# Graph attention and graph convolution layers with residual normalisation

A Trainium2 kernel in raw Bass, and a series of changes to it. Each change is traced through the code, then its result is given.

The kernel builds an edge-count matrix and attention logits, runs eight attention heads for each half of the nodes, then a second attention stage and a graph convolution. In `attention_heads` each matrix except those of the denominator product is split into a high and a low part, and `split_products` sums three matmuls per pair in PSUM. For each head the tensor engine forms the denominators and `y`, then walks the twelve entries of `STEPS`: a "B" step computes a hidden block from `yh` and `yl`, and a "C" step adds it into banks 0 to 5. Meanwhile the scalar, vector and gpsimd engines apply the activations, make the low parts and build the next head's weights. Counting semaphores, several with a starting count, order the engines and the reuse of the two- to four-slot buffers.

## The inputs

The reference program's inputs, by name, type and shape:

~~~text
x: float32 [1024, 768]
src: int32 [16384]
dst: int32 [16384]
L0_gnn_W1: float32 [768, 6144]
L0_gnn_a_src1: float32 [8, 768]
L0_gnn_a_dst1: float32 [8, 768]
L0_gnn_b1: float32 [6144]
L0_gnn_W2: float32 [6144, 768]
L0_gnn_a_src2: float32 [1, 768]
L0_gnn_a_dst2: float32 [1, 768]
L0_gnn_b2: float32 [768]
L1_gnn_W1: float32 [768, 768]
L1_gnn_b1: float32 [768]
L1_gnn_W2: float32 [768, 768]
L1_gnn_b2: float32 [768]
~~~

## The kernel

This version passes the check below. Parts that the changes do not touch are left out, as marked.

~~~python
import concourse.bass as bass
from concourse import mybir
from contextlib import ExitStack
F32 = mybir.dt.float32
F32R = mybir.dt.float32r
BF16 = mybir.dt.bfloat16
F16 = mybir.dt.float16
I16 = mybir.dt.int16
I32 = mybir.dt.int32
ALU = mybir.AluOpType
ACT = mybir.ActivationFunctionType
AX = mybir.AxisListType
P = 128
N = 1024
NB = N // P
D = 768
FB = D // P
HC = D // 2
H = 8
E = 16384
ET = E // P
HALF = N // 2
HNB = HALF // P
LN_EPS = 1e-5
DEN_EPS = 1e-16
SLOPE = 0.2
NOT_LINKED = -1e30
LOWEST = -3.0e38
SBUF_FROM = 16512
SBUF_TO = 229344
def split_products(nc, out, stationary, moving, first, last, grouped=True):
    (sh, sl), (mh, ml) = stationary, moving
    nc.tensor.matmul(out, sh, mh, start=first, stop=False, skip_group_check=not grouped)
    nc.tensor.matmul(out, sh, ml, start=False, stop=False, skip_group_check=not grouped)
    return nc.tensor.matmul(out, sl, mh, start=False, stop=last, skip_group_check=not grouped)
def gnn_resnorm(nc, x, src, dst, gat_w1, gat_a_src1, gat_a_dst1, gat_b1, gat_w2, gat_a_src2, gat_a_dst2, gat_b2,
# ... lines 37 to 39 left out
    def sem(name):
        held.append(nc.alloc_semaphore(name=name))
        return held[-1]
    def end_of_stage():
        nc.clear_and_free_semaphores(held)
        held.clear()
        nc.all_engine_barrier()
    with ctx:
        place = [SBUF_FROM]
        def sb(name, shape, dt, at=place):
            size = 2 if dt in (BF16, F16, I16) else 4
            for n in shape[1:]:
                size *= n
# ... lines 53 to 66 left out
        FREE = place[0]
        banks = [ctx.enter_context(nc.psum_tensor(f"bank{i}", [P, 512], F32)) for i in range(8)]
        logits_d = nc.dram_tensor("logits_scratch", [2 * H, N], F32, kind="Internal").ap()
        expo_d = nc.dram_tensor("expo_scratch", [2 * H, N], F32, kind="Internal").ap()
        logits2_d = nc.dram_tensor("logits2_scratch", [NB, P], F32, kind="Internal").ap()
        expo2_d = nc.dram_tensor("expo2_scratch", [2, NB, P], F32, kind="Internal").ap()
        dinv_d = nc.dram_tensor("dinv_scratch", [NB, P], F32, kind="Internal").ap()
        mask_d = nc.dram_tensor("mask_scratch", [P, NB * N], BF16, kind="Internal").ap()
        h2_d = nc.dram_tensor("h2_scratch", [N, D], F32, kind="Internal").ap()
        g_d = nc.dram_tensor("g_scratch", [N, D], F32, kind="Internal").ap()
        x1_d = nc.dram_tensor("x1_scratch", [N, D], F32, kind="Internal").ap()
# ... lines 78 to 85 left out
def graph_and_logits(nc, ctx, sb, sem, FREE, banks, t):
# ... lines 87 to 144 left out
    with nc.Block() as block:
# ... lines 146 to 165 left out
            def load_row(h, i):
                sp.dma_start(row_bc[i][:, :], logits_d[bass.ds(h * 2, 1), :].rearrange("a n -> (a n)").partition_broadcast(P)).then_inc(row_in[i], 16)
# ... lines 168 to 182 left out
        @block.gpsimd
        def _(pool):
            nc.gpsimd.memset(ident[:, :], 0.0).then_inc(const_g, 1)
            nc.gpsimd.iota(node_i[:, :], pattern=[[1, N]], base=0, channel_multiplier=0).then_inc(const_g, 1)
            nc.gpsimd.iota(quad_i[:, :], pattern=[[1, ET // 4], [0, 4]], base=0, channel_multiplier=0).then_inc(const_g, 1)
            nc.gpsimd.iota(block_i[:, :], pattern=[[P, NB]], base=0, channel_multiplier=0).then_inc(const_g, 1)
            pool.wait_ge(const_g, 4)
            nc.gpsimd.affine_select(out=ident[:, :], in_=ident[:, :], compare_op=ALU.not_equal, fill=1.0, base=0,
                                    pattern=[[-1, P]], channel_multiplier=1).then_inc(const_g, 1)
        @block.vector
        def _(dve):
# ... lines 194 to 207 left out
            nc.vector.tensor_reduce(span[:, 0:1], edge_f[:, 1, :], AX.X, ALU.min).then_inc(span_done, 1)
            nc.vector.tensor_reduce(span[:, 1:2], edge_f[:, 1, :], AX.X, ALU.max).then_inc(span_done, 1)
            dve.wait_ge(span_done, 2)
            nc.vector.tensor_scalar(touch[:, 0, :], block_f[:, :], span[:, 0:1], float(-P), ALU.subtract, ALU.is_gt).then_inc(span_done, 1)
# ... lines 212 to 221 left out
            dve.wait_ge(range_done, 2)
            nc.vector.tensor_reduce(range_f[0:NB, 0:1], touchT[0:NB, 0, :], AX.X, ALU.max).then_inc(range_done, 1)
            nc.vector.tensor_reduce(range_f[0:NB, 1:2], touchT[0:NB, 1, :], AX.X, ALU.max).then_inc(range_done, 1)
            dve.wait_ge(range_done, 4)
            nc.vector.tensor_scalar(range_f[0:NB, 0:1], range_f[0:NB, 0:1], 1.0, -1.0, ALU.max, ALU.mult).then_inc(range_done, 1)
            dve.wait_ge(range_done, 5)
            nc.vector.tensor_scalar(range_f[0:NB, 2:3], range_f[0:NB, 0:1], float(ET // 4), None, ALU.add).then_inc(range_done, 1)
            dve.wait_ge(range_done, 6)
            nc.vector.tensor_tensor(range_f[0:NB, 3:4], range_f[0:NB, 1:2], range_f[0:NB, 2:3], ALU.subtract).then_inc(range_done, 1)
            dve.wait_ge(range_done, 7)
            nc.vector.tensor_scalar(range_f[0:NB, 3:4], range_f[0:NB, 3:4], 1.0, None, ALU.max).then_inc(range_done, 1)
            dve.wait_ge(range_done, 8)
            nc.vector.tensor_copy(range_i[0:NB, :], range_f[0:NB, 2:4]).then_inc(range_done, 1)
# ... lines 235 to 253 left out
            nc.vector.tensor_scalar(deg[:, :], deg[:, :], 1.0, None, ALU.add).then_inc(deg_step, 1)
            dve.sem_inc(v_sum, 2)
            with dve.Fori(0, H // 2) as pair:
                for i in range(2):
# ... lines 258 to 273 left out
            for h in range(H):
                dve.wait_ge(row_in[h % 2], 16 * (h // 2 + 1))
                for b in range(NB):
                    if h * NB + b >= 2:
                        dve.wait_ge(top_sum, h * NB + b - 1)
                    nc.vector.tensor_tensor_reduce(out=junk[b % 2][:, :], in0=mask[:, b, :], in1=row_bc[h % 2][:, :], scale=1.0, scalar=LOWEST,
                                                   op0=ALU.add, op1=ALU.max, accum_out=top[:, h, b:b + 1]).then_inc(top_sum, 1)
            dve.wait_ge(top_sum, H * NB)
            nc.vector.tensor_tensor(top[:, :, :], top[:, :, :], by_head[:, 1, :, :], ALU.add).then_inc(expo_step, 1)
            dve.wait_ge(expo_step, 1)
            nc.vector.scalar_tensor_tensor(out=top[:, :, :], in0=top[:, :, :], scalar=SLOPE, in1=top[:, :, :], op0=ALU.mult, op1=ALU.max).then_inc(expo_step, 1)
            dve.wait_ge(expo_step, 2)
            nc.vector.tensor_tensor(expo[:, :, 0, :].rearrange("p b h -> p h b"), by_head[:, 1, :, :], top[:, :, :], ALU.subtract).then_inc(expo_step, 1)
# ... lines 287 to 289 left out
        def _(act):
            for g in range(2 * FB):
                f, hf = g // 2, g % 2
                act.wait_ge(xT_full, g + 1)
                nc.scalar.copy(xT[:, f, hf * 512:(hf + 1) * 512], banks[4 + g % 2][:, :]).then_inc(xT_done, 1)
            act.wait_ge(bT_full, 2)
            nc.scalar.copy(bias1[:, :], banks[7][:, 0:H * FB]).then_inc(bT_done, 1)
            nc.scalar.copy(gcn_bias1[:, :], banks[7][:, P:P + FB]).then_inc(bT_done, 1)
            def turn_out(b):
                act.wait_ge(turned_full, b + 1)
                for i in range(2):
                    nc.scalar.copy(countT[:, 4 * i:4 * i + 4, b * P:(b + 1) * P],
                                   banks[4 + i][:, :].rearrange("p (s d) -> p s d", s=4)).then_inc(turned_out, 1)
            for b in range(NB):
                act.wait_ge(count_full, b + 1)
                if b >= 2:
                    act.wait_ge(turned_full, b - 1)
                    act.wait_ge(mask_done, b - 1)
                for i in range(2):
                    nc.scalar.activation(count[b % 2][:, i * 512:(i + 1) * 512], banks[2 * (b % 2) + i][:, :], ACT.Copy,
                                         accum_out=deg_parts[:, b, i:i + 1]).then_inc(count_out, 1)
                if b >= 1:
                    turn_out(b - 1)
            turn_out(NB - 1)
            act.wait_ge(deg_step, 2)
            nc.scalar.activation(deg[:, :], deg[:, :], ACT.Sqrt).then_inc(root_done, 1)
            for i in range(2):
                act.wait_ge(logitT_full, i + 1)
                nc.scalar.copy(logitT[:, i * 512:(i + 1) * 512], banks[i][0:2 * H, :]).then_inc(logitT_done, 1)
            act.wait_ge(dinvT_full, 1)
            nc.scalar.copy(dinvT[:, :], banks[7][0:NB, 0:P]).then_inc(dinvT_done, 1)
            act.wait_ge(expo_full, 1)
            for i in range(2):
                nc.scalar.copy(expoT[:, i * 512:(i + 1) * 512], banks[i][0:2 * H, :]).then_inc(expoT_done, 1)
        @block.tensor
        def _(pe):
# ... lines 326 to 343 left out
            def turn(b):
                pe.wait_ge(count_out, 2 * b + 2)
                if b == 0:
                    pe.wait_ge(xT_done, 2 * FB)
                else:
                    pe.wait_ge(turned_out, 2 * b)
                for s in range(NB):
# ... lines 351 to 384 left out
            last.then_inc(logit_full, 1)
            pe.wait_ge(dinv_done, 1)
            pe.wait_ge(bT_done, 2)
            nc.tensor.transpose(banks[7][0:NB, 0:P], dinv[:, :], ident[:, :]).then_inc(dinvT_full, 1)
            pe.wait_ge(expo_step, 4)
            for b in range(NB):
                last = nc.tensor.transpose(banks[b // 4][0:2 * H, (b % 4) * P:(b % 4 + 1) * P], expo[:, b, :, :].rearrange("p k h -> p (k h)"), ident[:, :])
            last.then_inc(expo_full, 1)
STEPS = [("B", 0), ("B", 1)] + [s for k in range(2, FB) for s in (("C", k - 2), ("B", k))] + [("C", FB - 2), ("C", FB - 1)]
AT = {s: n for n, s in enumerate(STEPS)}
NS = len(STEPS)
RAW, PARTS = 3, 4
def attention_heads(nc, ctx, sb, sem, FREE, banks, half, t):
    x, countT, ident, ones, zero_r = t["x"], t["countT"], t["ident"], t["ones"], t["zero_r"]
    src_logit, src_logit02, bias1, expo_d = t["src_logit"], t["src_logit02"], t["bias1"], t["expo_d"]
    gat_w1, gat_w2 = t["gat_w1"], t["gat_w2"]
    n = f"_{half}"
    at = [FREE]
    xh = sb("xh" + n, [P, NB, D], F32R, at)
    xl = sb("xl" + n, [P, NB, D], F32R, at)
    ph = sb("ph" + n, [P, NB, HALF], F32R, at)
    pl = sb("pl" + n, [P, NB, HALF], F32R, at)
    yh = sb("yh" + n, [P, FB, HALF], F32R, at)
    yl = sb("yl" + n, [P, FB, HALF], F32R, at)
    hh = sb("hh" + n, [P, 3, HALF], F32R, at)
    hl = sb("hl" + n, [P, 3, HALF], F32R, at)
    wh = sb("wh" + n, [P, PARTS, D], F32R, at)
    wl = sb("wl" + n, [P, PARTS, D], F32R, at)
    wr = sb("wr" + n, [P, RAW, D], F32, at)
    xraw = nc.alloc_sbuf_tensor_at("xraw" + n, [P, NB, D], F32, offset=at[0] - 4 * D * (2 * PARTS + RAW))
    expo_bc = sb("expo_bc" + n, [P, 2, HALF], F32, at)
    e1 = sb("e1" + n, [P, 2, HALF], F32, at)
    e2 = sb("e2" + n, [P, 2, HALF], F32, at)
    pf = sb("pf" + n, [P, 2, HALF], F32, at)
    psum_rows = sb("psum_rows" + n, [P, HALF], F32, at)
    rden = sb("rden" + n, [P, HALF], F32, at)
    yf = sb("yf" + n, [P, 2, HALF], F32, at)
    he = sb("he" + n, [P, 2, HALF], F32, at)
    hr = sb("hr" + n, [P, 2, HALF], F32, at)
    x_in = sem("hx_in" + n)
    x_hi, x_lo = sem("x_hi" + n), sem("x_lo" + n)
    expo_in = sem("expo_in" + n)
    w_in = [sem(f"w_in{i}" + n) for i in range(RAW)]
    w_hi = sem("w_hi" + n)
    w_lo = sem("w_lo" + n)
    w_used = sem("w_used" + n)
    e_done = sem("e_done" + n)
    e_max = sem("e_max" + n)
    p_full = sem("p_full" + n)
    p_hi, p_lo = sem("p_hi" + n), sem("p_lo" + n)
    p_sum = sem("p_sum" + n)
    den_full, den_out, rden_done = sem("den_full" + n), sem("den_out" + n), sem("rden_done" + n)
    y_full = sem("y_full" + n)
    y_out, y_hi = sem("y_out" + n), sem("y_hi" + n)
    y_lo = sem("y_lo" + n)
    h_out = sem("h_out" + n)
    h_sum, h_hi = sem("h_sum" + n), sem("h_hi" + n)
    h_lo = sem("h_lo" + n)
    with nc.Block() as block:
        @block.sync
        def _(sp):
            def load_exponents(h):
                for k in range(2):
                    sp.dma_start(expo_bc[:, k, :], expo_d[bass.ds(h + k * H, 1), half * HALF:(half + 1) * HALF].rearrange("a n -> (a n)").partition_broadcast(P)).then_inc(expo_in, 16)
            def head(h, build_next):
                if build_next:
                    sp.wait_ge(e_done, h * 8 + 8)
                    load_exponents(h + 1)
                for s, (kind, k) in enumerate(STEPS):
                    i = s % RAW
                    sp.wait_ge(w_lo, h * NS + (s + 1))
                    if kind == "B":
                        sp.dma_start(wr[:, i, :].rearrange("p (f c) -> p f c", f=FB),
                                     gat_w1[:, bass.ds(h * D + k * P, P)].rearrange("(f p) c -> p f c", p=P)).then_inc(w_in[i], 16)
                    else:
                        sp.dma_start(wr[:, i, :], gat_w2[bass.ds(h * D + k * P, P), :]).then_inc(w_in[i], 16)
            sp.dma_start(xraw[:, :, :], x.rearrange("(b p) f -> p b f", p=P)).then_inc(x_in, 16)
            load_exponents(0)
            with sp.Fori(0, H - 1) as h:
                head(h, True)
            head(H - 1, False)
        @block.gpsimd
        def _(pool):
            pool.sem_inc(p_sum, 1)
            def sum_rows(v):
                for i in range(1, NB):
                    pool.wait_ge(p_full, v * 8 + (i + 3))
                    if i >= 2:
                        pool.wait_ge(p_sum, v * 7 + i)
                    before = pf[:, 0, :] if i == 1 else psum_rows[:, :]
                    nc.gpsimd.tensor_tensor(psum_rows[:, :], before, pf[:, i % 2, :], ALU.add).then_inc(p_sum, 1)
            sum_rows(0)
            with pool.Fori(0, H - 1) as h:
                pool.wait_ge(den_full, h + 1)
                sum_rows(h + 1)
        @block.scalar
        def _(act):
            def exponentials(v, i):
                if i == 0:
                    act.wait_ge(expo_in, v * 32 + 32)
                act.wait_ge(p_full, v * 8 + (i + 1))
                nc.scalar.activation(e1[:, i % 2, :], expo_bc[:, 0, :], ACT.Exp, bias=src_logit[:, bass.ds(v, 1), i])
                nc.scalar.activation(e2[:, i % 2, :], expo_bc[:, 1, :], ACT.Exp, bias=src_logit02[:, bass.ds(v, 1), i]).then_inc(e_done, 1)
            def weight_high(v, i):
                act.wait_ge(p_full, v * 8 + (i + 3))
                nc.scalar.copy(ph[:, i, :], pf[:, i % 2, :]).then_inc(p_hi, 1)
            def chunk_high(h, s):
                act.wait_ge(w_in[s % RAW], h * (NS // RAW * 16) + (s // RAW + 1) * 16)
                act.wait_ge(w_used, h * NS + (s + 1))
                nc.scalar.copy(wh[:, s % PARTS, :], wr[:, s % RAW, :]).then_inc(w_hi, 1)
            def build_first():
                for i in range(NB + 1):
                    if i < NB:
                        exponentials(0, i)
                    if i >= 1:
                        weight_high(0, i - 1)
            def head(h, build_next):
                for f in range(FB):
                    if f < PARTS:
                        chunk_high(h, f)
                    act.wait_ge(y_out, h * FB + (f + 1))
                    nc.scalar.copy(yh[:, f, :], yf[:, f % 2, :]).then_inc(y_hi, 1)
                if build_next:
                    act.wait_ge(y_full, h * FB + FB)
                for s, (kind, k) in enumerate(STEPS):
                    if build_next and s < NB:
                        exponentials(h + 1, s)
                    if kind == "B":
                        act.wait_ge(w_used, h * NS + (s + 1 + PARTS))
                        act.wait_ge(h_lo, h * FB + (k + 1))
                        b = bias1[:, bass.ds(h * FB + k, 1)]
                        nc.scalar.activation(he[:, k % 2, :], banks[6 + (k + 1) % 2][:, :], ACT.Exp, bias=b)
                        nc.scalar.activation(hr[:, k % 2, :], banks[6 + (k + 1) % 2][:, :], ACT.Relu, bias=b).then_inc(h_out, 1)
                    if build_next and 1 <= s < NB + 1:
                        weight_high(h + 1, s - 1)
                    if s + PARTS < NS:
                        chunk_high(h, s + PARTS)
            act.wait_ge(x_in, 16)
            for i in range(NB):
                nc.scalar.copy(xh[:, i, :], xraw[:, i, :]).then_inc(x_hi, 1)
            act.wait_ge(x_lo, NB)
            act.sem_inc(h_out, 2)
            build_first()
            with act.Fori(0, H - 1) as h:
                head(h, True)
            head(H - 1, False)
        @block.vector
        def _(dve):
            def weight_products(v, i):
                dve.wait_ge(e_done, v * 8 + (i + 1))
                nc.vector.tensor_tensor(e1[:, i % 2, :], e1[:, i % 2, :], e2[:, i % 2, :], ALU.max).then_inc(e_max, 1)
                dve.wait_ge(e_max, v * 8 + (i + 1))
                dve.wait_ge(p_sum, v * 7 + (i if i < 2 else max(i - 2, 1) + 1))
                dve.wait_ge(p_lo, v * 8 + (i + 1))
                nc.vector.scalar_tensor_tensor(out=pf[:, i % 2, :], in0=e1[:, i % 2, :], scalar=1.0,
                                               in1=countT[:, i, half * HALF:(half + 1) * HALF], op0=ALU.min, op1=ALU.mult).then_inc(p_full, 1)
            def weight_low(v, i):
                dve.wait_ge(p_hi, v * 8 + (i + 1))
                nc.vector.tensor_tensor(pl[:, i, :], pf[:, i % 2, :], ph[:, i, :].bitcast(F32), ALU.subtract).then_inc(p_lo, 1)
            def chunk_low(h, s):
                dve.wait_ge(w_hi, h * NS + (s + 1))
                nc.vector.tensor_tensor(wl[:, s % PARTS, :], wr[:, s % RAW, :], wh[:, s % PARTS, :].bitcast(F32), ALU.subtract).then_inc(w_lo, 1)
            def y_low(h, f):
                dve.wait_ge(y_hi, h * FB + (f + 1))
                nc.vector.tensor_tensor(yl[:, f, :], yf[:, f % 2, :], yh[:, f, :].bitcast(F32), ALU.subtract).then_inc(y_lo, 1)
            def head(h, build_next):
                dve.wait_ge(den_full, h + 1)
                dve.wait_ge(y_out, h * FB)
                nc.vector.tensor_scalar(rden[:, :], banks[6][:, :], DEN_EPS, None, ALU.add).then_inc(den_out, 1)
                dve.wait_ge(den_out, h + 1)
                nc.vector.reciprocal(rden[:, :], rden[:, :]).then_inc(rden_done, 1)
                dve.wait_ge(rden_done, h + 1)
                for f in range(FB + 1):
                    if f < PARTS:
                        chunk_low(h, f)
                    if f < FB:
                        dve.wait_ge(y_full, h * FB + (f + 1))
                        dve.wait_ge(y_lo, h * FB + (f + 1))
                        nc.vector.tensor_tensor(yf[:, f % 2, :], banks[6 + (f + 1) % 2][:, :], rden[:, :], ALU.mult).then_inc(y_out, 1)
                    if f >= 1:
                        y_low(h, f - 1)
                for s, (kind, k) in enumerate(STEPS):
                    if build_next and s < NB:
                        weight_products(h + 1, s)
                    if kind == "B":
                        dve.wait_ge(h_out, h * FB + (k + 3))
                        nc.vector.scalar_tensor_tensor(out=he[:, k % 2, :], in0=he[:, k % 2, :], scalar=1.0, in1=hr[:, k % 2, :],
                                                       op0=ALU.min, op1=ALU.add).then_inc(h_sum, 1)
                        dve.wait_ge(h_sum, h * FB + (k + 1))
                        dve.wait_ge(h_lo, h * FB + k)
                        nc.vector.tensor_scalar(hh[:, k % 3, :], he[:, k % 2, :], 1.0, None, ALU.subtract).then_inc(h_hi, 1)
                        dve.wait_ge(h_hi, h * FB + (k + 1))
                        nc.vector.scalar_tensor_tensor(out=hl[:, k % 3, :], in0=he[:, k % 2, :], scalar=1.0, in1=hh[:, k % 3, :].bitcast(F32),
                                                       op0=ALU.subtract, op1=ALU.subtract).then_inc(h_lo, 1)
                    if build_next and 1 <= s < NB + 1:
                        weight_low(h + 1, s - 1)
                    if s + PARTS < NS:
                        chunk_low(h, s + PARTS)
            dve.sem_inc(w_lo, RAW)
            dve.sem_inc(p_full, 2)
            dve.sem_inc(p_lo, 2)
            dve.sem_inc(y_lo, 2)
            dve.sem_inc(h_lo, 2)
            for i in range(NB):
                dve.wait_ge(x_hi, i + 1)
                nc.vector.tensor_tensor(xl[:, i, :], xraw[:, i, :], xh[:, i, :].bitcast(F32), ALU.subtract).then_inc(x_lo, 1)
            dve.wait_ge(x_lo, NB)
            for i in range(NB + 1):
                if i < NB:
                    weight_products(0, i)
                if i >= 1:
                    weight_low(0, i - 1)
            with dve.Fori(0, H - 1) as h:
                head(h, True)
            head(H - 1, False)
        @block.tensor
        def _(pe):
            pe.wait_ge(x_lo, NB)
            for f in range(FB):
                nc.tensor.matmul(banks[f][:, :], zero_r[:, :], xl[:, 0, 0:HALF], start=True, stop=False, skip_group_check=True)
            pe.sem_inc(w_used, PARTS)
            def head(h):
                pe.wait_ge(p_sum, h * 7 + 8)
                pe.wait_ge(h_out, h * FB + 2)
                nc.tensor.matmul(banks[6][:, :], ones[:, :], psum_rows[:, :], start=True, stop=True).then_inc(den_full, 1)
                pe.wait_ge(p_lo, h * 8 + 10)
                for f in range(FB):
                    if f == 1:
                        pe.wait_ge(den_out, h + 1)
                    if f >= 2:
                        pe.wait_ge(y_out, h * FB + (f - 1))
                    fs = slice(f * P, (f + 1) * P)
                    for b in range(NB):
                        last = split_products(nc, banks[6 + (f + 1) % 2][:, :], (xh[:, b, fs], xl[:, b, fs]), (ph[:, b, :], pl[:, b, :]),
                                              b == 0, b == NB - 1)
                    last.then_inc(y_full, 1)
                for s, (kind, k) in enumerate(STEPS):
                    i = s % PARTS
                    pe.wait_ge(w_lo, h * NS + (s + 1 + RAW))
                    if kind == "B":
                        if k == 0:
                            pe.wait_ge(y_lo, h * FB + (FB + 2))
                        if k >= 2:
                            pe.wait_ge(h_out, h * FB + (k + 1))
                        for f in range(FB):
                            fs = slice(f * P, (f + 1) * P)
                            last = split_products(nc, banks[6 + (k + 1) % 2][:, :], (wh[:, i, fs], wl[:, i, fs]), (yh[:, f, :], yl[:, f, :]),
                                                  f == 0, f == FB - 1)
                    else:
                        pe.wait_ge(h_lo, h * FB + (k + 3))
                        for f in range(FB):
                            fs = slice(f * P, (f + 1) * P)
                            last = split_products(nc, banks[f][:, :], (wh[:, i, fs], wl[:, i, fs]), (hh[:, k % 3, :], hl[:, k % 3, :]),
                                                  False, False, grouped=False)
                    last.then_inc(w_used, 1)
            with pe.Fori(0, H) as h:
                head(h)
            for f in range(FB):
                nc.tensor.matmul(banks[f][:, :], zero_r[:, :], xl[:, 0, 0:HALF], start=False, stop=True, skip_group_check=True)
def hidden_to_rows(nc, ctx, sb, sem, FREE, banks, half, t):
    ident, h2_d = t["ident"], t["h2_d"]
    n = f"_{half}"
    at = [FREE]
    cols = sb("h2_cols" + n, [P, FB, HALF], F32, at)
    rows = sb("h2_rows" + n, [P, HNB, D], F32, at)
    cols_done, turned, rows_done, rows_out = (sem(s + n) for s in ("cols_done", "turned", "rows_done", "rows_out"))
    with nc.Block() as block:
        @block.scalar
        def _(act):
            for f in range(FB):
                nc.scalar.copy(cols[:, f, :], banks[f][:, :]).then_inc(cols_done, 1)
        @block.tensor
        def _(pe):
            pe.wait_ge(cols_done, FB)
            for b in range(HNB):
                pair = 2 * (b % 2)
                if b >= 2:
                    pe.wait_ge(rows_done, 2 * (b - 1))
                for i in range(2):
                    for j in range(3):
                        f = 3 * i + j
                        last = nc.tensor.transpose(banks[pair + i][:, j * P:(j + 1) * P], cols[:, f, b * P:(b + 1) * P], ident[:, :])
                    last.then_inc(turned, 1)
        @block.vector
        def _(dve):
            for b in range(HNB):
                for i in range(2):
                    dve.wait_ge(turned, 2 * b + i + 1)
                    nc.vector.tensor_copy(rows[:, b, i * HC:(i + 1) * HC], banks[2 * (b % 2) + i][:, 0:HC]).then_inc(rows_done, 1)
        @block.sync
        def _(sp):
            for b in range(HNB):
                sp.wait_ge(rows_done, 2 * b + 2)
                sp.dma_start(h2_d[half * HALF + b * P:half * HALF + (b + 1) * P, :], rows[:, b, :]).then_inc(rows_out, 16)
            sp.wait_ge(rows_out, 16 * HNB)
NORM_STEPS, NORM_ROOT = 6, 4
def normalise(nc, dve, row, stats, moments, root, n, added, step, root_done):
    dve.wait_ge(added, 2 * n + 2)
    for i in range(2):
        nc.vector.bn_stats(stats[:, i, :], row[:, i * HC:(i + 1) * HC]).then_inc(step, 1)
    dve.wait_ge(step, NORM_STEPS * n + 2)
    nc.vector.bn_aggr(moments, stats.rearrange("p i s -> p (i s)")).then_inc(step, 1)
    dve.wait_ge(step, NORM_STEPS * n + 3)
# ... lines 688 to 692 left out
def second_attention(nc, ctx, sb, sem, FREE, banks, t):
    x, countT, ident = t["x"], t["countT"], t["ident"]
    h2_d, mask_d, logits2_d, expo2_d = t["h2_d"], t["mask_d"], t["logits2_d"], t["expo2_d"]
    DX = D + 2
# ... lines 697 to 729 left out
    with nc.Block() as block:
        @block.sync
        def _(sp):
            for b in range(NB):
                if b >= 4:
                    sp.wait_ge(g_lo, b - 3)
                    sp.wait_ge(logit_sum, 2 * (b - 3))
                sp.dma_start(h2[:, b % 4, :], h2_d[b * P:(b + 1) * P, :]).then_inc(h2_in[b % 4], 16)
                if b == 0:
                    sp.dma_start(a2_bc[:, 0, :], t["gat_a_src2"].rearrange("a c -> (a c)").partition_broadcast(P)).then_inc(in_sem["a"], 16)
                    sp.dma_start(a2_bc[:, 1, :], t["gat_a_dst2"].rearrange("a c -> (a c)").partition_broadcast(P)).then_inc(in_sem["a"], 16)
                if b == 3:
                    sp.dma_start(mask[:, :, :].rearrange("p b n -> p (b n)"), mask_d).then_inc(in_sem["mask"], 16)
                    sp.dma_start(x1[:, :, :], x.rearrange("(b p) f -> p b f", p=P)).then_inc(in_sem["x"], 16)
                    sp.dma_start(b2_bc[:, :], t["gat_b2"].partition_broadcast(P)).then_inc(in_sem["b"], 16)
            sp.wait_ge(turned_out, 1)
            sp.dma_start(logits2_d, logit2T[:, :]).then_inc(logits_out, 16)
            sp.wait_ge(logits_out, 16)
            sp.dma_start(row_bc[:, :], logits2_d.rearrange("b p -> (b p)").partition_broadcast(P)).then_inc(in_sem["row"], 16)
            sp.wait_ge(turned_out, 2)
            sp.dma_start(expo2_d.rearrange("k b p -> (k b) p"), expoT[:, :]).then_inc(logits_out, 16)
            sp.wait_ge(logits_out, 32)
            sp.dma_start(expo_bc[:, :, :].rearrange("p k n -> p (k n)"), expo2_d.rearrange("k b p -> (k b p)").partition_broadcast(P)).then_inc(in_sem["expo"], 16)
        @block.scalar
        def _(act):
            for b in range(NB):
                act.wait_ge(h2_in[b % 4], 16 * (b // 4 + 1))
                nc.scalar.copy(gh[:, b, 0:D], h2[:, b % 4, :]).then_inc(g_hi, 1)
            act.wait_ge(turned, 1)
            nc.scalar.copy(logit2T[:, :], banks[0][0:NB, 0:P]).then_inc(turned_out, 1)
            act.wait_ge(turned, 2)
            nc.scalar.copy(expoT[:, :], banks[1][0:2 * NB, 0:P]).then_inc(turned_out, 1)
            act.wait_ge(in_sem["expo"], 16)
            for half in range(2):
                for i in range(NB + 1):
                    c = half * NB + i
                    if i < NB:
                        if c >= 2:
                            act.wait_ge(p_full, c - 1)
                        hs = slice(half * HALF, (half + 1) * HALF)
                        nc.scalar.activation(e1[:, i % 2, :], expo_bc[:, 0, hs], ACT.Exp, bias=logit2[:, 0, i:i + 1])
                        nc.scalar.activation(e2[:, i % 2, :], expo_bc[:, 1, hs], ACT.Exp, bias=logit02[:, i:i + 1]).then_inc(e_done, 1)
                    if i >= 1:
                        act.wait_ge(p_full, c)
                        nc.scalar.copy(ph[half][:, i - 1, :], pf[:, (i - 1) % 2, :]).then_inc(p_hi, 1)
            for b in range(NB):
                act.wait_ge(norm_step, NORM_STEPS * b + NORM_ROOT)
                nc.scalar.activation(root[:, b:b + 1], root[:, b:b + 1], ACT.Sqrt).then_inc(root_sem, 1)
        @block.vector
        def _(dve):
# ... lines 780 to 799 left out
            for b in range(NB):
                if b >= 2:
                    dve.wait_ge(top_sum, b - 1)
                nc.vector.tensor_tensor_reduce(out=junk[b % 2][:, :], in0=mask[:, b, :], in1=row_bc[:, :], scale=1.0, scalar=LOWEST,
                                               op0=ALU.add, op1=ALU.max, accum_out=top[:, b:b + 1]).then_inc(top_sum, 1)
            dve.wait_ge(top_sum, NB)
            nc.vector.tensor_tensor(top[:, :], top[:, :], logit2[:, 1, :], ALU.add).then_inc(small, 1)
            dve.wait_ge(small, 2)
            nc.vector.scalar_tensor_tensor(out=top[:, :], in0=top[:, :], scalar=SLOPE, in1=top[:, :], op0=ALU.mult, op1=ALU.max).then_inc(small, 1)
            dve.wait_ge(small, 3)
            nc.vector.tensor_tensor(expo[:, 0, :], logit2[:, 1, :], top[:, :], ALU.subtract).then_inc(small, 1)
            nc.vector.scalar_tensor_tensor(out=expo[:, 1, :], in0=logit2[:, 1, :], scalar=SLOPE, in1=top[:, :], op0=ALU.mult, op1=ALU.subtract).then_inc(small, 1)
            for half in range(2):
                for i in range(NB + 1):
                    c = half * NB + i
                    if i < NB:
                        dve.wait_ge(e_done, c + 1)
                        nc.vector.tensor_tensor(e1[:, i % 2, :], e1[:, i % 2, :], e2[:, i % 2, :], ALU.max).then_inc(e_max, 1)
                        dve.wait_ge(e_max, c + 1)
                        if c >= 2:
# ... lines 820 to 839 left out
        def _(pe):
            pe.wait_ge(logit_sum, 2 * NB)
            nc.tensor.transpose(banks[0][0:NB, 0:P], logit2[:, 0, :], ident[:, :]).then_inc(turned, 1)
            pe.wait_ge(small, 5)
            nc.tensor.transpose(banks[1][0:2 * NB, 0:P], expo[:, :, :].rearrange("p k b -> p (k b)"), ident[:, :]).then_inc(turned, 1)
            pe.wait_ge(turned_out, 2)
            pe.wait_ge(g_lo, NB)
            pe.wait_ge(g_one, 2)
            for b in range(NB):
                half, c = b // HNB, b % HNB
                pe.wait_ge(p_lo, NB * (half + 1))
                if b >= 4:
                    pe.wait_ge(bank_free, 2 * (b - 3))
                for i in range(2):
                    cs = slice(i * HC, (i + 1) * HC + 2 * i)
                    for s in range(NB):
                        bs = slice(c * P, (c + 1) * P)
                        last = split_products(nc, banks[2 * (b % 4) + i][:, 0:HC + 2 * i], (ph[half][:, s, bs], pl[half][:, s, bs]),
                                              (gh[:, s, cs], gl[:, s, cs]), s == 0, s == NB - 1)
                last.then_inc(agg_full, 1)
    return x1
def graph_convolution(nc, ctx, sb, sem, banks, x1, t):
# ... lines 862 to 894 left out
    c_step, c_f, c_hi, c_lo = sem("gc_step"), sem("gc_f"), sem("gc_hi"), sem("gc_lo")
    y_full, y_out, y_hi, y_lo = (sem(n) for n in ("gy_full", "gy_out", "gy_hi", "gy_lo"))
    h_out, h_lo = sem("gh_out"), sem("gh_lo")
    row_done = [sem("grow_s"), sem("grow_v")]
    rows_out = [sem(f"grows_out{i}") for i in range(2)]
# ... lines 900 to 902 left out
    CH = 2 * FB
    with nc.Block() as block:
        @block.sync
        def _(sp):
            sp.dma_start(x1_d.rearrange("(b p) f -> p b f", p=P), x1[:, :, :]).then_inc(x1_out, 16)
            sp.dma_start(dinv_bc[:, :], dinv_d.rearrange("b p -> (b p)").partition_broadcast(P)).then_inc(dinv_in, 16)
            for half in range(2):
                for s in range(CH):
                    g, k = half * CH + s, s % FB
                    if g >= RAW:
                        sp.wait_ge(w_lo, g - RAW + 1)
                    if s < FB:
                        sp.dma_start(wr[:, g % RAW, :].rearrange("p (f c) -> p f c", f=FB),
                                     gcn_w1[:, k * P:(k + 1) * P].rearrange("(f p) c -> p f c", p=P)).then_inc(w_in[g % RAW], 16)
                    else:
                        sp.dma_start(wr[:, g % RAW, :], gcn_w2[k * P:(k + 1) * P, :]).then_inc(w_in[g % RAW], 16)
                for c in range(HNB):
                    b = half * HNB + c
                    for i in range(2):
                        sp.wait_ge(row_done[i], b + 1)
                    sp.dma_start(g_d[b * P:(b + 1) * P, :], rows[:, b % 2, :]).then_inc(rows_out[b % 2], 16)
            sp.wait_ge(w_used, 2 * CH)
            for i in range(2):
                sp.wait_ge(rows_out[i], 16 * HNB)
            for b in range(NB):
                if b >= 2:
                    sp.wait_ge(g_lo, b - 1)
                sp.dma_start(rows[:, b % 2, :], g_d[b * P:(b + 1) * P, :]).then_inc(g_in[b % 2], 16)
                if b == 1:
                    sp.wait_ge(x1_out, 16)
                    sp.dma_start(x1[:, :, :], x1_d.rearrange("(b p) f -> p b f", p=P)).then_inc(x1_in, 16)
                    sp.dma_start(b2_bc[:, :], t["gcn_b2"].partition_broadcast(P)).then_inc(b2_in, 16)
            for n in range(NB):
                b = (n + HNB) % NB
                sp.wait_ge(norm_step, NORM_STEPS * (n + 1))
                sp.dma_start(out[b * P:(b + 1) * P, :], x1[:, b, :]).then_inc(out_done, 16)
            sp.wait_ge(out_done, 16 * NB)
        @block.gpsimd
        def _(pool):
            pool.wait_ge(x1_in, 16)
            pool.wait_ge(b2_in, 16)
            for n in range(NB):
                b = (n + HNB) % NB
                nc.gpsimd.tensor_tensor(x1[:, b, :], x1[:, b, :], b2_bc[:, :], ALU.add).then_inc(xb, 1)
        @block.scalar
        def _(act):
            def chunk_high(g):
                act.wait_ge(w_in[g % RAW], 16 * (g // RAW + 1))
                if g >= PARTS:
                    act.wait_ge(w_used, g - PARTS + 1)
                nc.scalar.copy(wh[:, g % PARTS, :], wr[:, g % RAW, :]).then_inc(w_hi, 1)
# ... lines 954 to 962 left out
            for half in range(2):
                for f in range(FB):
                    if f < PARTS:
                        chunk_high(half * CH + f)
                    act.wait_ge(y_out, half * FB + f + 1)
                    nc.scalar.copy(yh[:, f, :], yf[:, f % 2, :]).then_inc(y_hi, 1)
                for k in range(FB):
                    n = half * FB + k
                    act.wait_ge(w_used, half * CH + k + 1)
                    if n >= 2:
                        act.wait_ge(h_lo, n - 1)
                    nc.scalar.activation(hh[:, k, :], banks[2 + k % 2][:, :], ACT.Relu, bias=gcn_bias1[:, k:k + 1])
                    nc.scalar.activation(hf[:, k % 2, :], banks[2 + k % 2][:, :], ACT.Relu, bias=gcn_bias1[:, k:k + 1]).then_inc(h_out, 1)
# ... lines 976 to 996 left out
        def _(dve):
            def chunk_low(g):
                dve.wait_ge(w_hi, g + 1)
                nc.vector.tensor_tensor(wl[:, g % PARTS, :], wr[:, g % RAW, :], wh[:, g % PARTS, :].bitcast(F32), ALU.subtract).then_inc(w_lo, 1)
# ... lines 1001 to 1003 left out
            def build_counts(m):
                half = counts[m][2]
                for i in range(NB + 1):
                    if i < NB:
                        c = i - half * HNB
                        loops = 0 <= c < HNB
                        if m * NB + i >= 2:
                            dve.wait_ge(c_lo, m * NB + i - 1)
                        nc.vector.tensor_copy(cf[:, i % 2, :], countT[:, i, half * HALF:(half + 1) * HALF]).then_inc(c_step if loops else c_f, 1)
                        if loops:
                            dve.wait_ge(c_step, m * HNB + c + 1)
# ... lines 1015 to 1027 left out
            for half in range(2):
                hs = slice(half * HALF, (half + 1) * HALF)
                for f in range(FB + 1):
                    if f < PARTS:
                        chunk_low(half * CH + f)
                    if f < FB:
                        n = half * FB + f
                        dve.wait_ge(y_full, n + 1)
                        if n >= 2:
                            dve.wait_ge(y_lo, n - 1)
                        nc.vector.tensor_tensor(yf[:, f % 2, :], banks[f % 2][:, :], dinv_bc[:, hs], ALU.mult).then_inc(y_out, 1)
                    if f >= 1:
                        dve.wait_ge(y_hi, half * FB + f)
                        nc.vector.tensor_tensor(yl[:, f - 1, :], yf[:, (f - 1) % 2, :], yh[:, f - 1, :].bitcast(F32), ALU.subtract).then_inc(y_lo, 1)
                for k in range(FB):
                    dve.wait_ge(h_out, half * FB + k + 1)
                    nc.vector.tensor_tensor(hl[:, k, :], hf[:, k % 2, :], hh[:, k, :].bitcast(F32), ALU.subtract).then_inc(h_lo, 1)
                    if k + PARTS < CH:
                        chunk_low(half * CH + k + PARTS)
# ... lines 1047 to 1070 left out
        def _(pe):
            pe.wait_ge(x_lo, NB)
            for half in range(2):
# ... lines 1074 to 1077 left out
                for f in range(FB):
                    if f >= 2:
                        pe.wait_ge(y_out, half * FB + f - 1)
                    else:
                        emptied(f)
                    fs = slice(f * P, (f + 1) * P)
# ... lines 1084 to 1086 left out
                for k in range(FB):
# ... lines 1088 to 1091 left out
                    if k >= 2:
                        pe.wait_ge(h_out, half * FB + k - 1)
                    else:
                        emptied(2 + k)
                    for f in range(FB):
# ... lines 1097 to 1099 left out
                    last.then_inc(w_used, 1)
                pe.wait_ge(h_lo, half * FB + FB)
                for i in range(2):
                    if half:
# ... lines 1104 to 1130 left out
_INS = ["x", "src", "dst", "L0_gnn_W1", "L0_gnn_a_src1", "L0_gnn_a_dst1", "L0_gnn_b1", "L0_gnn_W2", "L0_gnn_a_src2", "L0_gnn_a_dst2",
        "L0_gnn_b2", "L1_gnn_W1", "L1_gnn_b1", "L1_gnn_W2", "L1_gnn_b2"]
def kernel(**inputs):
# ... lines 1134 to 1139 left out
    for name in _INS:
        a = _np.ascontiguousarray(inputs[name])
        arrays[f"in_{name}"] = a
        args.append(nc.dram_tensor(f"in_{name}", a.shape, _mybir.dt.from_np(a.dtype), kind="ExternalInput").ap())
    out = nc.dram_tensor("out_0", (N, D), _mybir.dt.float32, kind="ExternalOutput").ap()
# ... lines 1145 to 1148 left out
~~~

## The check

Each version is built for the chip and then run in the instruction-level simulator with its race detector on. The run must end, and the outputs must be finite and agree with the reference within bounds. A version can fail by a data race (a PSUM bank conflict among them), a semaphore race, a deadlock, NaN or inf, wrong values, a read of memory that it has not written, or a refusal by the build. The simulator fills memory that was never written with NaN and refuses most reads of bytes that still belong to an earlier tile.

## Change 1, to the kernel above

~~~diff
--- before.py
+++ after.py
@@ -511,7 +511,7 @@
                         exponentials(h + 1, s)
                     if kind == "B":
                         act.wait_ge(w_used, h * NS + (s + 1 + PARTS))
-                        act.wait_ge(h_lo, h * FB + (k + 1))
+                        act.wait_ge(h_lo, h * FB + (k + 2))
                         b = bias1[:, bass.ds(h * FB + k, 1)]
                         nc.scalar.activation(he[:, k % 2, :], banks[6 + (k + 1) % 2][:, :], ACT.Exp, bias=b)
                         nc.scalar.activation(hr[:, k % 2, :], banks[6 + (k + 1) % 2][:, :], ACT.Relu, bias=b).then_inc(h_out, 1)
~~~

In `attention_heads`, the scalar engine's wait on `h_lo` before each "B" step's two activations goes from `h * FB + (k + 1)` to `h * FB + (k + 2)`. Two things are to be checked: whether the vector engine can reach the `h_lo` increment now awaited without anything the scalar engine issues after that wait, and whether `he` and `hr` slot `k % 2` have been read before the activations overwrite them.

`dve.sem_inc(h_lo, 2)` starts `h_lo` at 2 and every "B" step of the vector engine adds one. "B" k - 1 of head h therefore leaves 2 + 6h + k, the count now awaited. For k = 0 that is the previous head's sixth increment, or the starting 2 in head 0. To reach it the vector engine needs `h_out` at h * FB + (k + 2), the starting 2 plus 6h + k pairs of activations, all issued at earlier steps. Its `e_done`, `p_hi` and `w_hi` waits up to there name `exponentials`, `weight_high` and `chunk_high` calls that the scalar queue has already passed, and `p_sum` comes from gpsimd adding weights already built. The count needs nothing behind the wait.

Slot `k % 2` was last filled two "B" steps earlier, across heads too since `FB` is 6. Three vector instructions read it, chained by the `h_sum` and `h_hi` waits, and the last one adds to `h_lo`. A count that includes the step after that one includes all three reads, so the activations overwrite a finished slot.

Verdict: it passes the check.

Result: the version passed the check.

## Change 2, to the kernel above

~~~diff
--- before.py
+++ after.py
@@ -435,7 +435,8 @@
     p_sum = sem("p_sum" + n)
     den_full, den_out, rden_done = sem("den_full" + n), sem("den_out" + n), sem("rden_done" + n)
     y_full = sem("y_full" + n)
-    y_out, y_hi = sem("y_out" + n), sem("y_hi" + n)
+    y_out = sem("y_out" + n)
+    y_hi = sem("y_hi" + n)
     y_lo = sem("y_lo" + n)
     h_out = sem("h_out" + n)
     h_sum, h_hi = sem("h_sum" + n), sem("h_hi" + n)
@@ -465,12 +466,12 @@
             head(H - 1, False)
         @block.gpsimd
         def _(pool):
-            pool.sem_inc(p_sum, 1)
+            pool.sem_inc(p_sum, 2)
             def sum_rows(v):
                 for i in range(1, NB):
                     pool.wait_ge(p_full, v * 8 + (i + 3))
                     if i >= 2:
-                        pool.wait_ge(p_sum, v * 7 + i)
+                        pool.wait_ge(p_sum, v * 7 + (i + 1))
                     before = pf[:, 0, :] if i == 1 else psum_rows[:, :]
                     nc.gpsimd.tensor_tensor(psum_rows[:, :], before, pf[:, i % 2, :], ALU.add).then_inc(p_sum, 1)
             sum_rows(0)
@@ -502,7 +503,7 @@
                 for f in range(FB):
                     if f < PARTS:
                         chunk_high(h, f)
-                    act.wait_ge(y_out, h * FB + (f + 1))
+                    act.wait_ge(y_out, h * FB + (f + 2))
                     nc.scalar.copy(yh[:, f, :], yf[:, f % 2, :]).then_inc(y_hi, 1)
                 if build_next:
                     act.wait_ge(y_full, h * FB + FB)
@@ -534,7 +535,7 @@
                 dve.wait_ge(e_done, v * 8 + (i + 1))
                 nc.vector.tensor_tensor(e1[:, i % 2, :], e1[:, i % 2, :], e2[:, i % 2, :], ALU.max).then_inc(e_max, 1)
                 dve.wait_ge(e_max, v * 8 + (i + 1))
-                dve.wait_ge(p_sum, v * 7 + (i if i < 2 else max(i - 2, 1) + 1))
+                dve.wait_ge(p_sum, v * 7 + (i + 1 if i < 2 else max(i - 2, 1) + 2))
                 dve.wait_ge(p_lo, v * 8 + (i + 1))
                 nc.vector.scalar_tensor_tensor(out=pf[:, i % 2, :], in0=e1[:, i % 2, :], scalar=1.0,
                                                in1=countT[:, i, half * HALF:(half + 1) * HALF], op0=ALU.min, op1=ALU.mult).then_inc(p_full, 1)
@@ -549,7 +550,7 @@
                 nc.vector.tensor_tensor(yl[:, f, :], yf[:, f % 2, :], yh[:, f, :].bitcast(F32), ALU.subtract).then_inc(y_lo, 1)
             def head(h, build_next):
                 dve.wait_ge(den_full, h + 1)
-                dve.wait_ge(y_out, h * FB)
+                dve.wait_ge(y_out, h * FB + 1)
                 nc.vector.tensor_scalar(rden[:, :], banks[6][:, :], DEN_EPS, None, ALU.add).then_inc(den_out, 1)
                 dve.wait_ge(den_out, h + 1)
                 nc.vector.reciprocal(rden[:, :], rden[:, :]).then_inc(rden_done, 1)
@@ -571,7 +572,7 @@
                         nc.vector.scalar_tensor_tensor(out=he[:, k % 2, :], in0=he[:, k % 2, :], scalar=1.0, in1=hr[:, k % 2, :],
                                                        op0=ALU.min, op1=ALU.add).then_inc(h_sum, 1)
                         dve.wait_ge(h_sum, h * FB + (k + 1))
-                        dve.wait_ge(h_lo, h * FB + k)
+                        dve.wait_ge(h_lo, h * FB + (k + 1))
                         nc.vector.tensor_scalar(hh[:, k % 3, :], he[:, k % 2, :], 1.0, None, ALU.subtract).then_inc(h_hi, 1)
                         dve.wait_ge(h_hi, h * FB + (k + 1))
                         nc.vector.scalar_tensor_tensor(out=hl[:, k % 3, :], in0=he[:, k % 2, :], scalar=1.0, in1=hh[:, k % 3, :].bitcast(F32),
@@ -584,7 +585,8 @@
             dve.sem_inc(p_full, 2)
             dve.sem_inc(p_lo, 2)
             dve.sem_inc(y_lo, 2)
-            dve.sem_inc(h_lo, 2)
+            dve.sem_inc(h_lo, 3)
+            dve.sem_inc(y_out, 1)
             for i in range(NB):
                 dve.wait_ge(x_hi, i + 1)
                 nc.vector.tensor_tensor(xl[:, i, :], xraw[:, i, :], xh[:, i, :].bitcast(F32), ALU.subtract).then_inc(x_lo, 1)
@@ -604,7 +606,7 @@
                 nc.tensor.matmul(banks[f][:, :], zero_r[:, :], xl[:, 0, 0:HALF], start=True, stop=False, skip_group_check=True)
             pe.sem_inc(w_used, PARTS)
             def head(h):
-                pe.wait_ge(p_sum, h * 7 + 8)
+                pe.wait_ge(p_sum, h * 7 + 9)
                 pe.wait_ge(h_out, h * FB + 2)
                 nc.tensor.matmul(banks[6][:, :], ones[:, :], psum_rows[:, :], start=True, stop=True).then_inc(den_full, 1)
                 pe.wait_ge(p_lo, h * 8 + 10)
@@ -612,7 +614,7 @@
                     if f == 1:
                         pe.wait_ge(den_out, h + 1)
                     if f >= 2:
-                        pe.wait_ge(y_out, h * FB + (f - 1))
+                        pe.wait_ge(y_out, h * FB + f)
                     fs = slice(f * P, (f + 1) * P)
                     for b in range(NB):
                         last = split_products(nc, banks[6 + (f + 1) % 2][:, :], (xh[:, b, fs], xl[:, b, fs]), (ph[:, b, :], pl[:, b, :]),
@@ -631,7 +633,7 @@
                             last = split_products(nc, banks[6 + (k + 1) % 2][:, :], (wh[:, i, fs], wl[:, i, fs]), (yh[:, f, :], yl[:, f, :]),
                                                   f == 0, f == FB - 1)
                     else:
-                        pe.wait_ge(h_lo, h * FB + (k + 3))
+                        pe.wait_ge(h_lo, h * FB + (k + 4))
                         for f in range(FB):
                             fs = slice(f * P, (f + 1) * P)
                             last = split_products(nc, banks[f][:, :], (wh[:, i, fs], wl[:, i, fs]), (hh[:, k % 3, :], hl[:, k % 3, :]),
~~~

The change raises the starting counts of `p_sum` and `h_lo` by one, gives `y_out` a starting count of one, raises many waits on these semaphores by one, and splits a declaration. Two things are to be checked: whether the activations into `he` and `hr` run only after slot `k % 2` has been read, and whether each `p_sum` wait still stands for the same completed addition into `psum_rows`.

`h_lo` now starts at 3, while the scalar engine still waits for `h * FB + (k + 1)`, so this wait alone covers only "B" k - 3. The line above it, `act.wait_ge(w_used, h * NS + (s + 1 + PARTS))`, needs tensor steps 0 to s of head h. For k >= 2 these include "C" k - 2, just before "B" k in `STEPS`, whose matmuls wait for `h_lo` at 3 + 6h + (k - 1): the increment of the last reader of `he` in "B" k - 2. For k = 0 and 1 the previous head's "C" 4 and 5 do the same. The Trainium skill's TensorE page has matmuls completing in program order, so slot `k % 2` has been read.

Addition i of head v leaves `p_sum` at 2 + 7v + i. gpsimd's 7v + i + 1 is addition i - 1. The vector engine's 7v + 1 and 7v + 2 are the previous head's sixth and seventh additions, and from i = 2 it awaits addition max(i - 2, 1), which reads the old weight. The tensor engine's 7h + 9 is the seventh. Every `y_out` wait rises with its start.

Verdict: it passes the check.

Result: the version passed the check.

## Change 3, on top of change 2

~~~diff
--- before.py
+++ after.py
@@ -512,7 +512,7 @@
                         exponentials(h + 1, s)
                     if kind == "B":
                         act.wait_ge(w_used, h * NS + (s + 1 + PARTS))
-                        act.wait_ge(h_lo, h * FB + (k + 1))
+                        act.wait_ge(h_lo, h * FB + (k + 2))
                         b = bias1[:, bass.ds(h * FB + k, 1)]
                         nc.scalar.activation(he[:, k % 2, :], banks[6 + (k + 1) % 2][:, :], ACT.Exp, bias=b)
                         nc.scalar.activation(hr[:, k % 2, :], banks[6 + (k + 1) % 2][:, :], ACT.Relu, bias=b).then_inc(h_out, 1)
@@ -606,7 +606,7 @@
                 nc.tensor.matmul(banks[f][:, :], zero_r[:, :], xl[:, 0, 0:HALF], start=True, stop=False, skip_group_check=True)
             pe.sem_inc(w_used, PARTS)
             def head(h):
-                pe.wait_ge(p_sum, h * 7 + 9)
+                pe.wait_ge(p_sum, h * 7 + 8)
                 pe.wait_ge(h_out, h * FB + 2)
                 nc.tensor.matmul(banks[6][:, :], ones[:, :], psum_rows[:, :], start=True, stop=True).then_inc(den_full, 1)
                 pe.wait_ge(p_lo, h * 8 + 10)
~~~

The scalar engine's `h_lo` wait before the "B" activations rises by one, and the tensor engine's `p_sum` wait before the `ones` matmul falls from `h * 7 + 9` to `h * 7 + 8`. Two things are to be checked: whether the vector engine can reach the awaited `h_lo` count without later scalar work, and whether `psum_rows` holds its last addition when that matmul reads it.

`h_lo` starts at 3, so "B" j of head h leaves 4 + 6h + j, and the raised count `h * FB + (k + 2)` is met by "B" k - 2. For k = 0 and 1 that is the previous head's "B" 4 and 5, or the starting 3 in head 0. The activations those steps consume precede the wait on the scalar queue, so the count is reachable.

`p_sum` starts at 2 and gains one per addition, seven per head, so the seventh addition of head h leaves 7h + 9. The tensor engine now waits for 7h + 8, which the sixth supplies. gpsimd's own wait before its seventh addition, `v * 7 + (i + 1)` with i = 7, is also 7v + 8. One increment releases both the `ones` matmul, which reads `psum_rows`, and the addition, which rewrites `psum_rows`. The matmul's other wait, `h_out` at `h * FB + 2`, concerns earlier heads, and `p_lo` is awaited only after it. The addition's other wait, `p_full`, concerns the weights. Nothing orders read against write, already in head 0: a data race on `psum_rows`.

Verdict: it fails with a data race.

Result: the version failed with a data race.

~~~text
RaceCondition: Single-core race (core 0)
WRITE(psum_rows_0_2002) without proper synchronization with prior op READ(psum_rows_0_2002) which is PE instruction #497, but this WRITE is only synchronized with PE instructions through #490.
Prior Instruction I-3114 :  PE Matmult wait:S[h_out_0]>=R[PE_tmp_3111] out=[dt.float32@bank6_set:[[512, 128], [1, 512]]] in=[dt.float32@psum_rows_0_2002_set:[[512, 128], [1, 512]], dt.float32@ones_51_set:[[128, 128], [1, 128]]] start_tensor_calc=True stop_tensor_calc=True tile_size=(128, 128) tile_position=(0, 0)  update:S[den_full_0]++1
Current Instruction I-2183 :  PL TensorTensor wait:S[p_sum_0]>=8 out=[dt.float32@psum_rows_0_2002_set:[[512, 128], [1, 512]]] in=[dt.float32@psum_rows_0_2002_set:[[512, 128], [1, 512]], dt.float32@pf_0_2001_set+512:[[1024, 128], [1, 512]]] op=AluOpType.add  update:S[p_sum_0]++1
~~~

## Change 4, on top of change 2

~~~diff
--- before.py
+++ after.py
@@ -512,7 +512,7 @@
                         exponentials(h + 1, s)
                     if kind == "B":
                         act.wait_ge(w_used, h * NS + (s + 1 + PARTS))
-                        act.wait_ge(h_lo, h * FB + (k + 1))
+                        act.wait_ge(h_lo, h * FB + (k + 2))
                         b = bias1[:, bass.ds(h * FB + k, 1)]
                         nc.scalar.activation(he[:, k % 2, :], banks[6 + (k + 1) % 2][:, :], ACT.Exp, bias=b)
                         nc.scalar.activation(hr[:, k % 2, :], banks[6 + (k + 1) % 2][:, :], ACT.Relu, bias=b).then_inc(h_out, 1)
~~~

The scalar engine's wait on `h_lo` before the "B" activations rises from `h * FB + (k + 1)` to `h * FB + (k + 2)`, with the starting count of `h_lo` at 3. Two things are to be checked: whether `he` and `hr` slot `k % 2` have been read before being overwritten, and whether the awaited `h_lo` count is reachable at the first "B" steps of every head.

`dve.sem_inc(h_lo, 3)` and one increment per "B" step leave 4 + 6h + j after "B" j of head h. The awaited `h * FB + (k + 2)` is therefore the increment of "B" k - 2, the previous user of slot `k % 2`; `FB` is 6, so the parity carries across heads. In that step the first vector instruction reads `he` and `hr`, the second waits on `h_sum` and reads `he`, and the third waits on `h_hi`, reads `he` and adds to `h_lo`. The count proves that all three have finished.

In head 0 the first two "B" steps ask for 2 and 3, which the starting 3 meets. In head h they ask for 6h + 2 and 6h + 3, left by "B" 4 and "B" 5 of head h - 1. Those vector steps need activations that the scalar engine issued in head h - 1, and the weight and chunk work around them ends at step 8 of that head, so nothing from head h is involved. For k >= 2 the activations of "B" k - 2 stand earlier in the same scalar loop. Every count is reachable.

Verdict: it passes the check.

Result: the version passed the check.

## Change 5, on top of change 4

~~~diff
--- before.py
+++ after.py
@@ -550,7 +550,7 @@
                 nc.vector.tensor_tensor(yl[:, f, :], yf[:, f % 2, :], yh[:, f, :].bitcast(F32), ALU.subtract).then_inc(y_lo, 1)
             def head(h, build_next):
                 dve.wait_ge(den_full, h + 1)
-                dve.wait_ge(y_out, h * FB + 1)
+                dve.wait_ge(y_out, h * FB)
                 nc.vector.tensor_scalar(rden[:, :], banks[6][:, :], DEN_EPS, None, ALU.add).then_inc(den_out, 1)
                 dve.wait_ge(den_out, h + 1)
                 nc.vector.reciprocal(rden[:, :], rden[:, :]).then_inc(rden_done, 1)
@@ -572,7 +572,7 @@
                         nc.vector.scalar_tensor_tensor(out=he[:, k % 2, :], in0=he[:, k % 2, :], scalar=1.0, in1=hr[:, k % 2, :],
                                                        op0=ALU.min, op1=ALU.add).then_inc(h_sum, 1)
                         dve.wait_ge(h_sum, h * FB + (k + 1))
-                        dve.wait_ge(h_lo, h * FB + (k + 1))
+                        dve.wait_ge(h_lo, h * FB + k)
                         nc.vector.tensor_scalar(hh[:, k % 3, :], he[:, k % 2, :], 1.0, None, ALU.subtract).then_inc(h_hi, 1)
                         dve.wait_ge(h_hi, h * FB + (k + 1))
                         nc.vector.scalar_tensor_tensor(out=hl[:, k % 3, :], in0=he[:, k % 2, :], scalar=1.0, in1=hh[:, k % 3, :].bitcast(F32),
~~~

Two vector-engine waits fall by one: `y_out` before `rden` is rewritten, to `h * FB`, and `h_lo` before `hh` is written, to `h * FB + k`. Two things are to be checked: whether the previous head's last product into `yf` has finished reading `rden` before that rewrite, and whether all readers of `hh` slot `k % 3` have finished before the slot is overwritten.

`y_out` starts at 1, so `dve.wait_ge(y_out, h * FB)` now covers only product 4 of head h - 1, while product 5 also reads `rden`. After product 5 the vector engine runs `y_low(h - 1, 5)`, which waits for `y_hi` at 6h. The scalar copy giving that increment waits for `y_out` at 6(h - 1) + 7, the starting 1 plus all six products. The vector engine has therefore passed a wait that proves product 5 complete before it enters head h and rewrites `rden`. In head 0 there is no earlier reader.

`hh` slot `k % 3` was last used three "B" steps earlier, and its readers are the vector instruction that wrote `hl` and the tensor engine's "C" step. Before writing `hh`, the vector engine awaits `h_out` at `h * FB + (k + 3)`, the increment of activation pair k. The scalar engine issued that pair after `h_lo` at `h * FB + (k + 2)`, which counts "B" k - 2, and after `w_used` for tensor steps 0 to s, which cover the older "C" step, in the previous head for k < 3. Both readers are done.

Verdict: it passes the check.

Result: the version passed the check.
